# A change to a kernel

A Trainium2 kernel in raw Bass. Each change is traced through the code before it is run; then its result is given, and at the end why.

## The inputs

The reference program's inputs, by name, type and shape:

~~~text
x: float32 [3125, 128]
src: int32 [103125]
dst: int32 [103125]
L0_gnn_Wl1: float32 [128, 128]
L0_gnn_bl1: float32 [128]
L0_gnn_Wr1: float32 [128, 128]
L0_gnn_Wl2: float32 [128, 128]
L0_gnn_bl2: float32 [128]
L0_gnn_Wr2: float32 [128, 128]
L1_gnn_W_self: float32 [128, 128]
L1_gnn_b_self: float32 [128]
L1_gnn_W_neigh: float32 [128, 128]
L1_gnn_b_neigh: float32 [128]
L2_gnn_W_neigh1: float32 [128, 128]
L2_gnn_W_self1: float32 [128, 128]
L2_gnn_b_self1: float32 [128]
L2_gnn_W_neigh2: float32 [128, 128]
L2_gnn_W_self2: float32 [128, 128]
L2_gnn_b_self2: float32 [128]
L2_gnn_W_neigh3: float32 [128, 128]
L2_gnn_W_self3: float32 [128, 128]
L2_gnn_b_self3: float32 [128]
L3_gnn_Wq: float32 [128, 128]
L3_gnn_bq: float32 [128]
L3_gnn_Wk: float32 [128, 128]
L3_gnn_bk: float32 [128]
L3_gnn_Wv: float32 [128, 128]
L3_gnn_bv: float32 [128]
L3_gnn_Wo: float32 [128, 128]
L3_gnn_bo: float32 [128]
L3_gnn_gamma1: float32 [128]
L3_gnn_beta1: float32 [128]
L3_gnn_gamma2: float32 [128]
L3_gnn_beta2: float32 [128]
~~~

## The kernel

This version passes the check below. Parts that the changes do not touch are left out, as marked.

~~~python
from contextlib import ExitStack
import concourse.bass as bass
from concourse import mybir
F32 = mybir.dt.float32
BF16 = mybir.dt.bfloat16
I32 = mybir.dt.int32
ALU = mybir.AluOpType
ACT = mybir.ActivationFunctionType
AX = mybir.AxisListType
ENG = mybir.EngineType
P = 128
N = 3125
E = 103125
D = 128
H = 8
DH = D // H
NT = -(-N // P)
NP = NT * P
NA = 3136
CR = 7
NC = P * CR
WP = 12
UB = 8
GB = 4
TB = -(-(-(-E // P)) // (2 * UB))
GC = 4
GS = 6
GE = GC * GS * P
NG = -(-E // GE)
NS = -(-E // (GC * P))
LASTBASE = N - P
LEAD = 2
TW = D + H
NCE = -(-E // P)
DEG = 255
TURN = 4
PEELED = 5
AHEAD = 4
EARLY = 20
PAD_DST = 4096
PARTS = 3
YW = PARTS * D
PASSES = 7
X_IN = (0, 2, 3, 6)
X_OUT = (2, 3, 6)
S_IN = (1, 2, 3, 4, 5, 6)
# ... lines 47 to 56 stand in the diff
class Num:
    def __init__(self, c, k=None, m=2):
        self.c, self.k, self.m = c, k, m
    def __add__(self, n):
        return Num(self.c + n, self.k, self.m)
    def __sub__(self, n):
        return self + -n
    def value(self, scale=1):
        return self.c * scale if self.k is None else self.k * (self.m * scale) + self.c * scale
    def slot(self, n=2):
        return self.c % n
    def count(self, engine, sem, held=None):
        if self.c > 0:
            engine.wait_ge(sem, self.value())
            if held is not None:
                engine.sem_inc(held, 1)
    def landed(self, engine, sems, held=None):
        if self.c >= 0:
            n = len(sems)
            turn = (self.c // n + 1) * 16
            engine.wait_ge(sems[self.slot(n)], turn if self.k is None else self.k * (self.m // n * 16) + turn)
            if held is not None:
                engine.sem_inc(held, 1)
class Chain:
    def __init__(self, engine, sem):
        self.engine, self.sem, self.steps, self.turned = engine, sem, 0, 0
    def start(self, ins):
        ins.then_inc(self.sem, 1)
        self.steps += 1
        return self.steps
    def wait(self, number):
        self.engine.wait_ge(self.sem, self.turned + number)
    def settle(self):
        self.engine.wait_ge(self.sem, self.turned + self.steps)
    def step(self, ins):
        self.start(ins)
        self.settle()
    def loop(self, turns, per_turn, body):
        start = self.steps
        with self.engine.Fori(0, turns) as k:
            self.turned = k * per_turn
            body(k)
            assert self.steps - start == per_turn, (self.steps - start, per_turn)
        self.turned = 0
        self.steps = start + per_turn * turns
def over_tiles(chain, step, lag):
    for dt in range(PEELED):
        before = chain.steps
        step(Num(dt))
    def body(k):
        for j in range(TURN):
            step(Num(PEELED + j, k, TURN))
    chain.loop((NT - PEELED) // TURN, (chain.steps - before) * TURN, body)
    for dt in range(NT, NT + lag):
        step(Num(dt))
def over_tiles_ending(chain, step, lag):
    for dt in range(PEELED):
        before = chain.steps
        step(Num(dt))
    def body(k):
        for j in range(TURN):
            step(Num(PEELED + j, k, TURN))
    chain.loop((NT - PEELED) // TURN - 1, (chain.steps - before) * TURN, body)
    for dt in range(NT - TURN, NT + lag):
        step(Num(dt))
def exists(dt, lag):
    assert lag < PEELED
    return dt.k is not None or 0 <= dt.c - lag < NT
def stage(do, dt, lag):
    if exists(dt, lag):
        do(dt - lag)
def nth(passes, p, dt):
    return dt + NT * passes.index(p)
def rows(tensor, dt):
    return tensor[bass.ds(dt.value(P), P), :]
ALL = tuple(range(PASSES))
def program(nc, t):
    with ExitStack() as ctx:
        def dram(name, shape, dt=F32):
            return nc.dram_tensor(name, shape, dt, kind="Internal").ap()
# ... lines 137 to 161 left out
        with nc.Else():
            dense_layers(nc, t, v, counts, by_edge=True)
# ... lines 164 to 178 left out
def phase(nc, stack, tag="", clear=False):
    handles = []
    def sb(name, shape, dt=F32):
        return stack.enter_context(nc.sbuf_tensor(name + tag, shape, dt))
    def ps(name, n):
        return [stack.enter_context(nc.psum_tensor(f"{name}{i}{tag}", [P, 512], F32)) for i in range(n)]
    def sem(name):
        if not clear:
            return stack.enter_context(nc.semaphore(name + tag))
# ... lines 188 to 195 left out
def build_counts(nc, t, v, counts):
# ... lines 197 to 199 left out
    with ExitStack() as ctx:
# ... lines 201 to 258 left out
        def _(sp):
# ... lines 260 to 280 left out
        def _(pool):
# ... lines 282 to 327 left out
        def _(dve):
# ... lines 329 to 381 left out
            def turn(k, last=False, flag=False):
                for j in range(UB // GB):
# ... lines 384 to 388 left out
                    _, first = nc.values_load_multi_w_load_instructions(
                        pair_starts[:, :, bass.ds(k * (UB // 2) + j * (GB // 2), GB // 2), 0], engines=(ENG.DVE,), min_val=0,
                        max_val=NA - WP, skip_runtime_bounds_check_because="bounded above by the min, below by the node numbers")
                    for i in range(GB):
# ... lines 393 to 395 left out
                        window = cols[:, :, bass.ds(first[i % 2 * (GB // 2) + i // 2], WP)]
# ... lines 397 to 412 left out
        def _(act):
# ... lines 414 to 448 left out
        def _(pe):
# ... lines 450 to 470 left out
def dense_layers(nc, t, v, counts, by_edge=False):
    RING = 4
    with ExitStack() as ctx:
        sb, ps, sem = phase(nc, ctx, "_by_edge" if by_edge else "", clear=by_edge)
# ... lines 475 to 499 left out
        z_bank, t_bank, d_bank = ps("z_bank", AHEAD), ps("t_bank", 2), ps("d_bank", 2)
        BN, MV, SS, FAC, CNT, SS2, NRM, CLIP, MAXN, RMAX, LOG1, LOG2, RSTD, NB, VE = (
            slice(0, 6), slice(6, 8), 8, 9, 10, 11, 12, 13, 14, 15, 16, 17, 18, 19, 20)
        w_in, w_q = sems("w_in"), sem("wq_in")
# ... lines 504 to 514 left out
        z_ld, z_zeroed = (sems("z_ld"), sem("z_zeroed")) if by_edge else (None, None)
# ... lines 516 to 530 left out
        def sync_passes(sp, passes):
# ... lines 532 to 536 left out
            def load(p, dt):
# ... lines 538 to 551 left out
                if p and by_edge:
# ... lines 553 to 556 left out
            def load_next(p, dt):
                if dt.k is None and dt.c >= NT - 1:
                    if dt.c == NT - 1 and p < 6 and not by_edge:
# ... lines 560 to 572 left out
            def store(p, dt):
# ... lines 574 to 577 left out
                else:
                    (dt + 1).count(sp, qkv_ready, held)
                    sp.dma_start(rows(v.kv, dt), qkv[:, dt.slot(), 0:2 * D]).then_inc(s_st[n.slot()], 16)
                    if by_edge:
                        sp.dma_start(rows(v.q_table, dt), qkv[:, dt.slot(), 2 * D:3 * D]).then_inc(q_st[dt.slot()], 16)
            def store_queries(p, dt):
                n = nth(ALL, p, dt)
                if p == 6 and not by_edge:
                    (n + 1).count(sp, y_ready, held)
                    sp.dma_start(rows(v.query_parts, dt), q_part[:, dt.slot(), :]).then_inc(q_st[dt.slot()], 16)
            if by_edge:
# ... lines 589 to 595 left out
            for p in passes:
                if p == 6:
                    sp.wait_ge(z_ready, NT * 5)
                    sp.dma_start(wq, t["L3_gnn_Wq"]).then_inc(w_q, 16)
                    sp.dma_start(bq, t["L3_gnn_bq"].partition_broadcast(P)).then_inc(w_q, 16)
                if p == passes[0] and p:
                    load(p, Num(0))
                def step(dt):
                    first = dt.k is None and dt.c == 0
                    if not (p == 0 and dt.k is None and dt.c < 2):
                        load_next(p, dt)
                    if p and first:
# ... lines 608 to 611 left out
                    stage(lambda d: store_x(p, d), dt, LAG[p][0] + 1)
                    stage(lambda d: store_h(p, d), dt, LAG[p][1] + 1)
                    stage(lambda d: store(p, d), dt, min(LAG[p][3] + 2, PEELED - 1))
                    stage(lambda d: store_queries(p, d), dt, PEELED - 1)
                over_tiles_ending(sp_chain, step, PEELED - 1 if p == 6 else min(LAG[p][3] + 2, PEELED - 1))
            if 6 not in passes:
                return
            for sem_, n in ((s_st, nth(ALL, 6, Num(NT - 1))), (x_st, nth(X_OUT, 6, Num(NT - 1))), (h_st, Num(NT - 1)),
                            (q_st, Num(NT - 1))):
                for back in range(len(sem_)):
                    (n - back).landed(sp, sem_, held)
        def pool_passes(pool, passes):
            chain = pool_chain
            if 0 in passes:
                chain.step(nc.gpsimd.memset(y3[0][:, :, YW:YW + 2], 1.0))
                chain.step(nc.gpsimd.memset(one[:, :], 1.0))
                chain.step(nc.gpsimd.memset(root[:, :], 0.5))
                nc.gpsimd.memset(inv_root[:, :], -0.5).then_inc(consts, 1)
                pool.wait_ge(consts, 1)
            if by_edge:
                chain.step(nc.gpsimd.memset(z_in[:, :, :], 0.0))
                nc.gpsimd.memset(one[:, :], 1.0).then_inc(z_zeroed, 1)
                pool.wait_ge(z_zeroed, passes[0] + 1)
            def col(n, i):
                return stat[:, n.slot(RING), i:i + 1]
            def sum_norm(p, dt):
                n = nth(ALL, p, dt)
                if p in NORMED:
                    k = nth(NORMED, p, dt)
                    (k + 1).count(pool, ss_ready, held)
                    chain.step(nc.gpsimd.tensor_scalar(col(n, SS), col(n, SS), 1e-14 if p == 3 else 1e-24, None, ALU.max))
                    nc.gpsimd.tensor_tensor(col(n, FAC), col(n, SS), (root if p == 3 else inv_root)[:, :],
                                            ALU.pow).then_inc(power_ready, 1)
            def deviation(p, dt):
                n = nth(ALL, p, dt)
                if p in X_IN:
                    k = nth(X_IN, p, dt)
                    (k + 1).count(pool, var_ready, held)
                    chain.step(nc.gpsimd.tensor_scalar(col(n, VE), col(n, MV.start + 1), EPS_LN, None, ALU.add))
                    nc.gpsimd.tensor_tensor(col(n, RSTD), col(n, VE), inv_root[:, :], ALU.pow).then_inc(rstd_ready, 1)
            def h_norm(p, dt):
                n = nth(ALL, p, dt)
                if p == 2:
                    (dt + 1).count(pool, ss2_ready)
                    nc.gpsimd.tensor_tensor(col(n, NRM), col(n, SS2), root[:, :], ALU.pow).then_inc(norm_ready, 1)
            def self_term(p, dt):
                n = nth(ALL, p, dt)
                if p == 0 and dt.k is None and dt.c == 0:
                    weights_landed(pool, p)
                (n + 1).count(pool, ys_ready)
                (n - 2).landed(pool, s_st)
                nc.gpsimd.tensor_tensor(s_out[:, n.slot(), 0:D], ys[:, n.slot(), D:2 * D], bias[p % 2][:, 0:D],
                                        ALU.add).then_inc(s_ready, 1)
            for p in passes:
                if p:
                    weights_landed(pool, p)
                if p == 2:
                    nc.gpsimd.tensor_tensor(bias[0][:, 0:D], bias[0][:, 0:D], bias[0][:, D:2 * D], ALU.add).then_inc(bias_summed, 1)
                    pool.wait_ge(bias_summed, 1)
                def step(dt):
                    new_x, norm, _, last = LAG[p]
                    if p < 6:
                        stage(lambda d: self_term(p, d), dt, last + 1)
                    stage(lambda d: h_norm(p, d), dt, norm)
                    stage(lambda d: deviation(p, d), dt, new_x)
                    stage(lambda d: sum_norm(p, d), dt, 0)
                over_tiles(chain, step, LAG[p][3] + 1)
        def tensor_passes(pe, passes):
            chain = pe_chain
            pe.wait_ge(consts, 1)
            def transpose(p, dt):
                n = nth(ALL, p, dt)
                (n + 1).count(pe, h_ready)
                (n - 1).count(pe, hT_ready)
                nc.tensor.transpose(t_bank[n.slot()][:, 0:P], h[:, n.slot(), :], v.ident[:, :]).then_inc(t_done, 1)
            def products(p, dt):
                n = nth(ALL, p, dt)
                (n + 1).count(pe, hT_ready)
                if p < 6:
                    (n - 1).count(pe, ys_ready)
# ... lines 692 to 697 stand in the diff
                if p == 6:
                    ins = nc.tensor.matmul(out_[:, 2 * D:3 * D], hT[:, n.slot(), :], wq, start=True, stop=True)
                ins.then_inc(d_done, 1)
            def bank(p, dt):
                return z_bank[nth(S_IN, p, dt).slot(AHEAD)]
            def product(p, dt, source):
                width = YW + 1 if p == 1 else YW
                return nc.tensor.matmul(bank(p, dt)[:, 0:width], counts[:, bass.ds(dt.value(P) + source * NA, P)],
                                        y3[(p - 1) % 2][:, source, 0:width], start=source == 0, stop=source == NT - 1)
            def source_for_first_tiles(d):
                (d + 1).count(pe, y_ready)
                for n in range(AHEAD):
                    nc.tensor.matmul(z_bank[n][:, 0:YW + 1], counts[:, bass.ds(d.value(NA) + n * P, P)],
# ... lines 711 to 724 stand in the diff
                    for n in range(AHEAD):
                        ins = product(1, Num(n), source)
                        if source == NT - 1:
                            ins.then_inc(z_ready, 1)
            def neighbour_sum(p, dt):
                k = nth(S_IN, p, dt)
                begun = dt.k is None and dt.c < AHEAD
                if by_edge:
                    (k - (AHEAD - 1)).count(pe, z_read)
                    half = (k.c // 2 + 1) * 32
                    pe.wait_ge(z_ld[k.slot()], half if k.k is None else k.k * (k.m // 2 * 32) + half)
                    width = YW + 1 if p == 1 else YW
                    nc.tensor.matmul(bank(p, dt)[:, 0:width], v.ident[:, :], z_in[:, k.slot(), 0:width],
                                     start=True, stop=True).then_inc(z_ready, 1)
                    stage(lambda d: transpose(p, d), dt, TURNED[p])
                    stage(lambda d: products(p, d), dt, TURNED[p])
                    return
# ... lines 742 to 750 stand in the diff
                    ins = product(p, dt, source)
                    if source == NT - 1:
                        ins.then_inc(z_ready, 1)
                    if late:
                        for d, (turn, multiply) in enumerate(late):
                            if dt.c == AHEAD and source == turn:
                                transpose(p, Num(d))
# ... lines 758 to 771 stand in the diff
                        return
                    filling = dt.k is None and NT <= dt.c and 0 < p < 6 and not by_edge
                    if filling and dt.c == NT:
                        begin(p + 1, FILL[p][0])
                    stage(lambda d: transpose(p, d), dt, TURNED[p])
                    if filling:
                        begin(p + 1, FILL[p][1])
                    stage(lambda d: products(p, d), dt, TURNED[p])
                    if filling:
                        begin(p + 1, FILL[p][2])
                    if p == 0 and not by_edge:
# ... lines 783 to 790 stand in the diff
            act.wait_ge(consts, 1)
            if 0 in passes and not by_edge:
                chain.step(nc.scalar.activation(stat[:, 0, LOG1:LOG1 + 1], one[:, :], ACT.Ln))
            def col(n, i):
                return stat[:, n.slot(RING), i:i + 1]
            def turned(p, dt):
                n = nth(ALL, p, dt)
                (n + 1).count(act, t_done)
                (n - 1).count(act, d_done)
                nc.scalar.activation(hT[:, n.slot(), :], t_bank[n.slot()][:, 0:P], ACT.Copy).then_inc(hT_ready, 1)
            def second(p, dt):
                n = nth(ALL, p, dt)
                if p < 6:
                    (n + 1).count(act, d_done)
                    (n - 1).count(act, s_ready)
                    (n - 1).count(act, y_ready)
                    chain.step(nc.scalar.activation(ys[:, n.slot(), :], d_bank[n.slot()][:, 0:2 * D], ACT.Copy))
                    nc.scalar.activation(y3[p % 2][:, bass.ds(dt.value(), 1), 0:D].rearrange("p a d -> p (a d)"),
                                         ys[:, n.slot(), 0:D], ACT.Copy).then_inc(ys_ready, 1)
            def query_part(p, dt):
                if p == 6:
                    (dt + 1).count(act, qkv_ready)
                    if by_edge:
                        nth(ALL, p, dt - 1).count(act, y_ready)
                    else:
                        (dt - 2).landed(act, q_st)
                    nc.scalar.activation(q_part[:, dt.slot(), 0:D], qkv[:, dt.slot(), 2 * D:3 * D], ACT.Copy,
                                         scale=float(DH) ** -0.5).then_inc(part_ready, 1)
            def sum_squares(p, dt):
                n = nth(ALL, p, dt)
                if p in NORMED:
                    k = nth(S_IN, p, dt)
                    (k + 1).count(act, out_ready)
                    nc.scalar.activation(junk[:, :], out[:, n.slot(), :], ACT.Square, accum_out=col(n, SS)).then_inc(ss_ready, 1)
                    (nth(NORMED, p, dt) + 1).count(act, ss_ready)
            def tanh(p, dt):
                n = nth(ALL, p, dt)
                if p == 3:
                    (nth(SCALED, p, dt) + 1).count(act, clip_ready)
                    nc.scalar.activation(col(n, LOG1), col(n, CLIP), ACT.Tanh).then_inc(fn_ready, 1)
            def next_h(p, dt):
                n = nth(ALL, p, dt)
                (n - 1).count(act, t_done)
                if p == 6:
                    (dt - 2).landed(act, h_st)
                if p == 2:
                    (n - 1).count(act, h_ready)
                h_out = h[:, n.slot(), :]
                if p == 1:
                    (nth(NORMED, p, dt) + 1).count(act, power_ready)
                    nc.scalar.activation(h_out, out[:, n.slot(), :], ACT.Relu, scale=col(n, FAC)).then_inc(h_ready, 1)
                if p in (4, 5):
                    (nth(S_IN, p, dt) + 1).count(act, out_ready)
                    nc.scalar.activation(h_out, out[:, n.slot(), :], ACT.Relu).then_inc(h_ready, 1)
                if p in X_IN:
                    k = nth(X_IN, p, dt)
                    (k + 1).count(act, nb_ready)
                    x_now = x_in[:, k.slot(RING), :]
                    ins = nc.scalar.activation(plain[:, n.slot(), :] if p == 2 else h_out, x_now, ACT.Relu, bias=col(n, NB),
                                               scale=col(n, RSTD))
                    if p != 2:
                        ins.then_inc(h_ready, 1)
                    else:
                        chain.step(ins)
                        nc.scalar.activation(junk[:, :], plain[:, n.slot(), :], ACT.Square, accum_out=col(n, SS2)).then_inc(ss2_ready, 1)
                        (dt + 1).count(act, ss2_ready)
            def logs(p, dt):
                n = nth(ALL, p, dt)
                if p == 2:
                    (nth(SCALED, p, dt) + 1).count(act, clip_ready)
                    chain.step(nc.scalar.activation(col(n, LOG1), col(n, CLIP), ACT.Ln, bias=one[:, :]))
                    nc.scalar.activation(col(n, LOG2), col(n, CLIP), ACT.Ln, bias=one[:, :], scale=-1.0).then_inc(fn_ready, 1)
            def log_map(p, dt):
                n = nth(ALL, p, dt)
                h_out = h[:, n.slot(), :]
                if p == 2:
                    (dt + 1).count(act, fac_ready)
                    nc.scalar.activation(h_out, plain[:, n.slot(), :], ACT.Copy, scale=col(n, FAC)).then_inc(h_ready, 1)
            for p in passes:
                def step(dt):
# ... lines 871 to 887 left out
        def vector_passes(dve, passes):
# ... lines 889 to 891 left out
            def new_out(p, dt):
                n = nth(ALL, p, dt)
                this = out[:, n.slot(), :]
                if p:
                    k = nth(S_IN, p, dt)
                    z = z_bank[k.slot(AHEAD)]
# ... lines 898 to 973 left out
            def biased(p, dt):
# ... lines 975 to 977 left out
                if by_edge:
# ... lines 979 to 981 left out
            for p in passes:
                if p == 6:
                    weights_landed(dve, p)
                    dve.wait_ge(w_q, 32)
# ... lines 986 to 1009 left out
        if not by_edge:
            run(ALL)
            return
        for p in ALL:
            if p:
                sum_by_edge(nc, t, v, counts, z_bank[0], y3[(p - 1) % 2], f"_{p}")
            run((p,))
def attention(nc, t, v, counts):
# ... lines 1018 to 1022 left out
    with ExitStack() as ctx:
# ... lines 1024 to 1070 left out
        def sub(s):
            return s.k is not None or 0 <= s.c < NS
        def group(g):
            return g.k is not None or 0 <= g.c < NG
        def by_power(g):
            return g.k is None and g.c >= NG - 2
        def over_steps(step, chain=None, per_turn=0):
# ... lines 1078 to 1083 left out
            if chain is None:
# ... lines 1085 to 1090 left out
        def _(sp):
            sp.dma_start(src_cols[:, :], t["src_cols"]).then_inc(src_ld, 16)
            sp.dma_start(first_wide[:, :], t["group_first"].partition_broadcast(P)).then_inc(cols_ld, 16)
            def bases(pair, k=None):
                at = pair * 2 if k is None else k * 2 + pair * 2
                _, regs = nc.values_load_multi_w_load_instructions(
# ... lines 1097 to 1151 left out
        def _(pool):
# ... lines 1153 to 1155 left out
            def step(s, g, j):
                if sub(s):
# ... lines 1158 to 1160 left out
                    preloaded = s.k is None and s.c < RG - 1
# ... lines 1162 to 1178 left out
        def _(act):
# ... lines 1180 to 1189 left out
            def step(s, g, j):
# ... lines 1191 to 1202 left out
                ending = g.k is None and g.c == NG
# ... lines 1204 to 1218 left out
        def _(pe):
# ... lines 1220 to 1222 left out
            def step(s, g, j):
# ... lines 1224 to 1253 left out
                ending = g.k is None and g.c == NG
# ... lines 1255 to 1273 left out
        def _(dve):
# ... lines 1275 to 1337 left out
            def step(s, g, j):
                s1 = s - 1
                if sub(s):
                    turn = (s.c // RG + 1) * 16 * GC
                    dve.wait_ge(gathered[j], turn if s.k is None else s.k * (PAIR // RG * 16 * GC) + turn)
# ... lines 1343 to 1362 left out
                ending = g.k is None and g.c == NG
# ... lines 1364 to 1373 left out
def add_by_edge(nc, t, v, sb, stack, tag, bank, table=None):
    attend = table is None
    _, _, sem = phase(nc, stack, f"_ge{tag}", clear=True)
# ... lines 1377 to 1387 left out
    same, before = sb("same", [P, P], dt), sb("before", [P, P])
# ... lines 1389 to 1404 left out
    with nc.Block() as block:
        @block.sync
        def _(sp):
# ... lines 1408 to 1411 left out
            if table is not None:
# ... lines 1413 to 1422 left out
        def _(pool):
# ... lines 1424 to 1445 left out
        def _(act):
# ... lines 1447 to 1457 left out
        def _(pe):
# ... lines 1459 to 1467 left out
        def _(dve):
# ... lines 1469 to 1508 left out
def attention_by_edge(nc, t, v, work):
    with ExitStack() as ctx:
# ... lines 1511 to 1515 left out
        with ExitStack() as edge:
# ... lines 1517 to 1520 left out
            with nc.Block() as block:
                @block.sync
                def _(sp):
# ... lines 1524 to 1529 left out
                def _(dve):
# ... lines 1531 to 1535 left out
                def _(pe):
# ... lines 1537 to 1541 left out
                def _(act):
# ... lines 1543 to 1547 left out
def finish(nc, t, v, sums, tag=""):
    with ExitStack() as ctx:
# ... lines 1550 to 1580 left out
        def _(sp):
# ... lines 1582 to 1602 left out
        def _(pool):
# ... lines 1604 to 1633 left out
        def _(pe):
# ... lines 1635 to 1656 left out
        def _(act):
# ... lines 1658 to 1670 left out
        def _(dve):
            chain = Chain(dve, dve_steps)
            dve.wait_ge(w_in, 16 * 6)
            def step(dt):
                values, first, second, third, last = (dt - lag for lag in range(5))
                on = [exists(dt, lag) for lag in range(5)]
                s0, s1 = stat[:, 0, first.slot(RING), :], stat[:, 1, second.slot(RING), :]
                h1_now, h2_now = h1[:, first.slot(RING), :], h2[:, second.slot(RING), :]
# ... lines 1679 to 1684 left out
                if on[1]:
                    (first + 1).count(dve, a_done)
                    first.landed(dve, h_ld)
                    nc.vector.tensor_tensor(h1_now, a_bank[first.slot()][:, 0:P], h_in[:, first.slot(RING), :],
# ... lines 1689 to 1698 left out
                if on[1]:
                    (first + 1).count(dve, a_read)
# ... lines 1701 to 1761 left out
~~~

## The check

Each version is built for the chip and then run in the instruction-level simulator with its race detector on. The run must end, and the outputs must be finite and agree with the reference within bounds. A version can fail by a data race, a semaphore race, a deadlock, NaN or inf, wrong values, a read of memory that it has not written, or a refusal by the build. The simulator fills memory that was never written with NaN and refuses most reads of bytes that still belong to an earlier tile.

## Change 1, to the kernel above

~~~diff
--- before.py
+++ after.py
@@ -47,10 +47,11 @@
 NORMED = (1, 2, 3)
 LAG = {0: (0, 1, 0, 2), 1: (0, 1, 0, 3), 2: (1, 2, 3, 3), 3: (1, 2, 0, 2), 4: (0, 0, 0, 1), 5: (0, 0, 0, 1), 6: (0, 1, 0, 1)}
 SCALED = (2, 3)
-FILL = {1: (4, 5, 10), 2: (16, 4, 14), 3: (12, 4, 16), 4: (10, 4, 8), 5: (10, 4, 8)}
+FILL = {1: (4, 5, 10), 2: (16, 4, 14), 3: (12, 4, 16), 4: (16, 4, 20), 5: (16, 4, 20)}
 TURNED = {0: 2, 1: 3, 2: 3, 3: 2, 4: 1, 5: 1, 6: 2}
 TURN_AT = {1: (17, 24), 2: (20, 24), 3: (17, 24), 4: (17, 24), 5: (17, 24), 6: (6, 13)}
-LATE_TURNS = {1: ((14, 18), (22, 24)), 2: ((24, 24), (24, 24)), 3: ((24, 24), (24, 24), (24, 24))}
+LATE_TURNS = {1: ((14, 20), (22, 24)), 2: ((12, 18), (24, 24)), 3: ((16, 21), (24, 24), (24, 24))}
+LATE_TURN = 21
 EPS_LN = 1e-05
 class Scratch:
     pass
@@ -692,6 +693,8 @@
                 else:
                     if dt.k is None and dt.c < 2:
                         pe.wait_ge(ys_ready, NT * 6)
+                    if dt.k is None and dt.c == 0:
+                        pe.wait_ge(w_q, 32)
                     (dt - 1).count(pe, qkv_ready)
                 out_ = d_bank[n.slot()]
                 ins = nc.tensor.matmul(out_[:, 0:2 * D], hT[:, n.slot(), :], weights[p % 2][:, :], start=True, stop=True)
@@ -711,14 +714,18 @@
                                      y3[0][:, bass.ds(d.value(), 1), 0:YW + 1].rearrange("p a d -> p (a d)"),
                                      start=d.k is None and d.c == 0, stop=False)
             begun_products = [0] * (PASSES + 1)
+            begun_sources = [[0] * AHEAD for _ in range(PASSES + 1)]
             def begin(p, number):
                 for i in range(begun_products[p], min(begun_products[p] + number, AHEAD * EARLY)):
-                    n, source = divmod(i, EARLY)
+                    source, n = (i, 0) if i < EARLY else divmod(i - EARLY, AHEAD - 1)
+                    n += i >= EARLY
                     if source == 0:
                         (nth(S_IN, p, Num(n)) - (AHEAD - 1)).count(pe, z_read)
+                    if i == 0:
                         pe.wait_ge(y_ready, NT * (p - 1) + EARLY)
                     product(p, Num(n), source)
                     begun_products[p] = i + 1
+                    begun_sources[p][n] = source + 1
             def finish_first_pass(first):
                 for source in range(first, NT):
                     pe.wait_ge(y_ready, source + 1)
@@ -742,9 +749,9 @@
                 if begun and p == 1:
                     return
                 late = LATE_TURNS.get(p, ()) if dt.k is None and dt.c <= AHEAD else ()
-                if not begun:
+                first = begun_sources[p][dt.c] if begun else 0
+                if first == 0:
                     (k - (AHEAD - 1)).count(pe, z_read)
-                first = EARLY if begun else 0
                 for source in range(first, NT):
                     if begun and dt.c == 0:
                         pe.wait_ge(y_ready, NT * (p - 1) + source + 1)
@@ -758,14 +765,12 @@
                             if dt.c == AHEAD and source == multiply:
                                 products(p, Num(d))
                         continue
-                    if source == max(first, TURN_AT[p][0]):
+                    if source == max(first, LATE_TURN if begun else 0, TURN_AT[p][0]):
                         stage(lambda d: transpose(p, d), dt, TURNED[p])
-                    if source == max(first + 4, TURN_AT[p][1]):
+                    if source == max(first + 4, TURN_AT[p][1]) or (begun and source == NT - 1):
                         stage(lambda d: products(p, d), dt, TURNED[p])
             for p in passes:
                 weights_landed(pe, p)
-                if p == 6:
-                    pe.wait_ge(w_q, 32)
                 def step(dt):
                     if p and (dt.k is not None or dt.c < NT):
                         neighbour_sum(p, dt)
@@ -783,8 +788,6 @@
                         stage(source_for_first_tiles, dt, PEELED - 1)
                 if p == 1 and not by_edge:
                     finish_first_pass(NT + TURNED[0] - PEELED + 1)
-                if p > 1 and not by_edge:
-                    begin(p, AHEAD * EARLY)
                 over_tiles(chain, step, TURNED[p])
         def scalar_passes(act, passes):
             chain = act_chain
~~~

### Trace

1. The diff, in order.
 - `FILL[4]` and `FILL[5]` grow to (16, 4, 20). `LATE_TURNS` moves turns for passes 1, 2 and 3. `LATE_TURN = 21` is new.
 - `products`: for p == 6, tile 0, a wait `w_q >= 32` is added.
 - `begin`: the order of begun products changes (z_bank slots, z_read, y_ready), and `begun_sources` is recorded.
 - `neighbour_sum`: `first` comes from `begun_sources`, and the z_read wait follows it.
 - The source numbers for transpose and products change (t_bank, hT, d_bank; t_done, hT_ready, d_done).
 - The `w_q` wait before pass 6 and the call `begin(p, AHEAD * EARLY)` are removed.

2. Constants. NT = ceil(3125/128) = 25, AHEAD = 4, EARLY = 20. Filling steps are dt = 25 .. 24 + TURNED[p]. `FILL[p][0]` is used only at dt = 25, the other two in every filling step. Products begun:
 - for pass 2: 4 + 3·15 = 49
 - for pass 3: 16 + 3·18 = 70
 - for pass 4: 12 + 2·20 = 52
 - for passes 5 and 6: 16 + 4 + 20 = 40 each
 
 The cap is 80, and the removed call used to fill up to it.

3. Order inside `begin`. For i < 20, `source, n = (i, 0)`. For i = 20, 21, 22, divmod(i-20, 3) gives source 0 with n = 1, 2, 3. For i = 39, divmod(19, 3) = (6, 1), so source 6, n = 2. With 40 products `begun_sources` is [20, 7, 7, 6]; with 52 it is [20, 11, 11, 10]. Each tile gets its sources in increasing order from 0, and `start=source == 0` clears only that tile's own bank. The Trainium skill's PSUM page says that such a first matmul clears the bits of its whole bank. The four open groups sit in four banks, so no group loses its partial sum.

4. Is a bank restarted before DVE has read it? At source 0 of each n the wait is z_read >= k - 3, so tile k - 4, the last user of slot k % 4, has been read. For n = 3 of the next pass that is tile 24 of the current pass. Pass 1 meets it at dt = 26, after products of tile 22; pass 2 at dt = 25, after products of tile 22; pass 3 after tile 23; passes 4 and 5 after tile 24. The DVE step order is left out, but LAG's last entries (3, 3, 2, 1, 1) put the work beside tile 24 that needs products no later than tiles 21, 21, 22, 23, 23, whose products are issued. No cycle shows here.

5. Are the y3 rows written? i = 0 waits for y_ready of tile 19, which covers sources 0 to 19. Later, tile 0 of the pass waits for each of sources 20 to 24 before using it, and tiles 1 to 3 follow in program order. A tile that resumes at source 7 therefore reads landed rows. A tile never begun has `first == 0` and takes the z_read wait. This closes.

6. `w_q`. The first use of `wq` is the matmul in `products(6, Num(0))`, the lowest tile of the pass. The new wait has `dt.k is None and dt.c == 0` and stands ahead of it. The by-edge path calls the same function. SP issues the loads after z_ready >= 125, which pass 5 supplies. The moved wait covers every reader.

7. Late turns, all at dt.c = 4, where `first` = 0.
 - Pass 2: transpose 0 at source 12, products 0 at 18, both before z_ready of tile 4. In the steady loop transpose(d) stands at source 20 of tile d+3, before its z_ready, so h(d) needs at most z(d+2). Products(d) stand after z(d+3). For d = 0 these are tiles 2 and 3, both issued.
 - Pass 3: 16 and 21, with TURNED = 2; tiles 1 and 2 suffice.
 - Pass 1: 14 and 20; tiles 2 and 3 suffice.
 - Within each pair the transpose stands no later than the products.

8. Passes 4 and 5 have no late entry, and TURNED = 1. At dt.c = 1 in pass 5, `first` = 7. Transpose is at max(7, 21, 17) = 21. Products are at max(11, 24) = 24, and the added clause `begun and source == NT - 1` is also 24: one call, after the transpose. At dt.c = 1 in pass 4, `first` = 11 gives the same two places.

9. Pass 6 has `TURN_AT[6] = (6, 13)`, TURNED = 2, and no `LATE_TURNS` entry, so `late` is empty. dt.c = 0 and 1 have no tile dt - 2. At dt.c = 2, `begun` is true and `first = begun_sources[6][2]` = 7. The loop runs sources 7 to 24:
 - source 13: `max(first + 4, TURN_AT[p][1])` = max(11, 13) = 13, so `products(6, Num(0))` is emitted.
 - source 21: max(7, 21, 6) = 21, so `transpose(6, Num(0))` is emitted.
 - source 24: the `or` clause is true, so `products(6, Num(0))` is emitted again.
 
 In the old code `first` = 20 gave transpose at 20 and products at 24.

10. Can the first of these products proceed? n = 150, and `(n + 1).count(pe, hT_ready)` waits for hT_ready >= 151. Only `turned` on ACT increments hT_ready, once per tile, and for n = 150 it first waits for t_done >= 151. t_done is incremented only by `transpose`, once per tile. Passes 0 to 5 provide 150, and the 151st stands at source 21, behind the blocked wait on the same PE queue. Did an earlier double call raise hT_ready? A double products call would raise only d_done, and step 8 shows none. PE waits on ACT and ACT waits on PE.

11. Does any branch avoid it? `begin(6, ...)` runs in pass 5's only filling step at dt = 25, with exactly 40 products, at build time; nothing data-dependent changes 7. The by-edge path returns earlier in `neighbour_sum`, but the normal dense path takes this code. At dt.c = 3, `first` = 6 gives the same reversed order for tile 1, never reached.

12. Weighing. Steps 3 to 8 show no earlier race or bad value in the printed lines. The reversed order in pass 6 is certain on every schedule: the PE is expected to stop at hT_ready >= 151 with t_done at 150, after five message passes that run normally. The forecast is a deadlock.

Verdict before the run: it deadlocks (chance of passing: 3 in 100).

### Result

The version deadlocked.

~~~text
DeadlockException: Deadlock detected!
simulate(): machine quiescent with 6 timeline(s) still parked — deadlock:
  Core 0: ACT waits for PE, PE waits for ACT.
  The program has branches, so an instruction said to be still to come may never run.
  Core 0: ACT is stuck at I-10604 (EventSemaphore, just before kernel.py:803): t_done (Sem135) is 150 and must be >= 151. PE I-8485 (Matmult, kernel.py:687) would add 1, but comes 12 instructions after I-8472, where PE is stuck; 8 more instructions would add to it.
  Core 0: PE is stuck at I-8472 (EventSemaphore, just before kernel.py:700): hT_ready (Sem136) is 150 and must be >= 151. ACT I-10605 (Activation, kernel.py:803) would add 1, but comes 1 instruction after I-10604, where ACT is stuck; 8 more instructions would add to it.
  Core 0: DVE is stuck at I-12865 (TensorReduce, kernel.py:907): z_ready (Sem120) is 127 and must be >= 128. PE I-8488 (Matmult, kernel.py:708) would add 1, but comes 15 instructions after I-8472, where PE is stuck; 6 more instructions would add to it.
  Core 0: SP is stuck at I-2437 (EventSemaphore, just before kernel.py:544): out_ready (Sem122) is 127 and must be >= 128. DVE I-12868 (TensorScalarPtr, kernel.py:913) would add 1, but comes 2 instructions after I-12865, where DVE is stuck; 6 more instructions would add to it.
  Core 0: PL is stuck at I-3566 (EventSemaphore, just before kernel.py:651): var_ready (Sem126) is 77 and must be >= 78. DVE I-12876 (BNStatsAggregate, kernel.py:943) would add 1, but comes 7 instructions after I-12865, where DVE is stuck; 6 more instructions would add to it.
~~~

## Trying a fix

Steps 9 and 10 found this: PE waits at hT_ready 150 against 151, ACT at t_done 150 against 151. The added `or` kept source 13 from `TURN_AT[6]`. Begun tiles need one `products` call, after source 21; the shared condition is the place, since `TURN_AT[6]` also serves later tiles.

~~~diff
--- before.py
+++ after.py
@@ -768,5 +768,5 @@
                     if source == max(first, LATE_TURN if begun else 0, TURN_AT[p][0]):
                         stage(lambda d: transpose(p, d), dt, TURNED[p])
-                    if source == max(first + 4, TURN_AT[p][1]) or (begun and source == NT - 1):
+                    if source == (NT - 1 if begun else max(first + 4, TURN_AT[p][1])):
                         stage(lambda d: products(p, d), dt, TURNED[p])
             for p in passes:
~~~

A begun tile now turns at source 21 and multiplies once, at 24; pass 6 tiles 2 and 3 lose both the early call and the duplicate. Passes 2 to 5 keep their places, and later tiles of pass 6 keep 6 and 13. The patch adds no semaphore or storage. The remaining risk is a fault in the moved `w_q` wait or in the left-out orders that the deadlock hid; the counts of pass 6 appear to close, so passing is likely. Chance of passing: 90 in 100.

The patched version passed the check.

The pass confirms that one `products` call after the transpose removes the cycle, and bears out the moved `w_q` wait in the simulator; the patched version was not run on a chip. The patch cures the fault and gives up only the unusable early calls at source 13. `TURN_AT[6] = (6, 24)` would also order them, but would move the products of the later tiles of pass 6 from source 13 to 24 as well. "A begun tile now turns at source 21" is too wide: in passes 2 and 3, `late` makes begun tiles `continue`.

## Why change 1 failed

The deciding rule comes from the code: a wait must not precede, on its own queue, the instruction its count depends on. Before the change, `first` was `EARLY` for every begun tile, so in pass 6 the transpose at tiles 2 and 3 stood four sources ahead of the products. With the change, `first` is 7 and 6 there: `LATE_TURN` puts the transpose at source 21, and the products fall to source 13. A chip would be harmed too: the Trainium skill's hang page names unsatisfiable waits as a cause of hangs, and TensorE's only reordering is LDWEIGHTS pull-ahead.

The trace in hindsight. Step 9 decided it by evaluating both `max` expressions for pass 6, tile 2; step 10 closed the cycle. Both hold against the code and the message.

Step 4 rested on left-out DVE lines: it placed that work from `LAG`. The first run reached pass 6, so no z_read cycle stopped passes 1 to 5. That run said nothing of the final values; the patched version ran to the end and agreed with the reference within bounds. The double emission seen in step 9 is absent from the patched version, where the condition holds for source 24 alone on a begun tile.

To carry over. When the starting source of a loop becomes variable and one of two dependent emission points gets a new lower bound, evaluate both points for every pass and every begun tile. Check that the producer is still emitted first and that each is emitted exactly once.
